# A change to a kernel

A Trainium2 kernel in raw Bass. Each change is traced through the code before it is run; then its result is given, and at the end why.

## The inputs

The reference program's inputs, by name, type and shape:

~~~text
L0_attn_x: float32 [32, 256, 128]
L0_attn_Wq: float32 [128, 128]
L0_attn_bq: float32 [128]
L0_attn_Wk: float32 [128, 128]
L0_attn_bk: float32 [128]
L0_attn_Wv: float32 [128, 128]
L0_attn_bv: float32 [128]
L0_attn_Wo: float32 [128, 128]
L0_attn_bo: float32 [128]
L0_attn_prior_lambda: float32 []
L0_ffn_gate_w: float32 [12, 128]
L0_ffn_expert_bias: float32 [12]
L0_ffn_w1: float32 [8, 256, 128]
L0_ffn_w2: float32 [8, 128, 256]
~~~

## The kernel

This version passes the check below. Parts that the changes do not touch are left out, as marked.

~~~python
from contextlib import ExitStack
import concourse.bass as bass
from concourse import mybir
F32 = mybir.dt.float32
F32R = mybir.dt.float32r
BF16 = mybir.dt.bfloat16
I32 = mybir.dt.int32
ALU = mybir.AluOpType
ACT = mybir.ActivationFunctionType
AX = mybir.AxisListType
P = 128
def wait(eng, sem, value):
    if not (isinstance(value, int) and value <= 0):
        eng.wait_ge(sem, value)
# ... lines 15 to 21 left out
def build(nc, x, wq, bq, wk, bk, wv, bv, wo, bo, lam, gate, ebias, w1, w2, ident, tri, prior, out, reach):
    N, D = x.shape
    E = gate.shape[1]
    FE = w1.shape[1] // 256
    L = prior.shape[0]
# ... lines 27 to 35 left out
    DENSE = (1, 7)
# ... lines 37 to 40 left out
    TS = max(n for _, n in SEG)
    GS = 256
    groups = [FE * n * P // GS if q in DENSE else (2 * n * P + FE * (GS - 1)) // GS for q, (_, n) in enumerate(SEG)]
# ... lines 44 to 64 left out
    ROUTED = [q for q in range(NSEG) if q not in DENSE]
# ... lines 66 to 68 left out
    chunks = [(n + 3) // 4 for n in tiles]
# ... lines 70 to 74 left out
    _, DE = counted(DENSE, [n // 2 for n in tiles])
    LB, _ = counted(DENSE, chunks)
    K0 = through(chunks)
    KB, KE = counted(ROUTED, chunks)
    H0 = through((n + 7) // 8 for n in tiles)
    OFF = [tiles[0] if q == 1 else 0 for q in range(NSEG)]
    def chunk(q, k):
        return 4 * k, min(4 * k + 4, tiles[q])
# ... lines 83 to 88 left out
    def added(b, step, q, t0, t1, each=1):
        for i, t in enumerate(range(t0, t1)):
# ... lines 91 to 96 left out
    for j in range(9):
        added(17 + j, 0, 3, 2 * j, 2 * j + 2)
    added(25, 2, 3, 18, 20)
    added(26, 0, 3, 20, 24)
    added(30, 0, 4, 12, 14)
    added(31, 0, 4, 14, 22)
    added(32, 0, 4, 22, 24)
    def plan(nxt):
        if not nxt:
            return {}
        nk = chunks[nxt]
# ... lines 108 to 118 stand in the diff
            for i, g in enumerate(groups_at):
                plans.setdefault(g, []).append((what, i))
        return plans
    BESIDE = 9
    def landed(q):
        return sum(32 * tiles[i] for i in ROUTED[NTH[q] % 2:NTH[q] + 1:2])
    assert D == P and FE * 256 == w1.shape[1] and KT == 2 and G * J == H and E == 12 and FE == 8
    ROOM = {q: (CAP[q], NTH[q] % 2) for q in ROUTED}
    xg_all = {(n, i): nc.dram_tensor(f"xg{n}_{i}", (n * GS, 2 * D), BF16).ap() for n, i in sorted(set(ROOM.values()))}
    yg_all = {(n, i): nc.dram_tensor(f"yg{n}_{i}", (n * GS + 16, D), F32).ap() for n, i in sorted(set(ROOM.values()))}
    kq_kept = nc.dram_tensor("kq_kept", (P, 4, L), BF16).ap()
    PARTS = {room: {ROOM[3]: 2, ROOM[4]: 5}.get(room, 1) for room in ROOM.values()}
    xg = {q: xg_all[ROOM[q]] for q in ROUTED}
    yg = {q: yg_all[ROOM[q]] for q in ROUTED}
    with ExitStack() as ctx:
        def sb(name, shape, dt=F32):
            return ctx.enter_context(nc.sbuf_tensor(name, shape, dt))
        def sem(name):
            return ctx.enter_context(nc.semaphore(name))
        x_all = sb("x_all", [P, TILES * D])
        big = sb("big", [P, 2 * YB * D])
        w1_f = big[:, 0:FE * 256].rearrange("p (e f) -> p e f", f=256)
        y_back = big[:].rearrange("p (t c d) -> p t c d", c=2, d=D)
# ... lines 142 to 147 stand in the diff
        tri_f = sb("tri_f", [P, P])
        tri_h = sb("tri_h", [P, P], BF16)
        ones_h = sb("ones_h", [P, P], BF16)
        zeros = sb("zeros", [P, 2 * D], BF16)
        rank = sb("rank", [P, E])
        first_slot = sb("first_slot", [P, NG])
        neg_half = sb("neg_half", [P, TS])
        stats = sb("stats", [P, TS, 6])
        meanvar = sb("meanvar", [P, TS, 2])
        var_eps = sb("var_eps", [P, TS])
        rstd = sb("rstd", [P, TS])
        xn = sb("xn", [P, XB, D])
        xs = sb("xs", [P, 2, TS, 2 * D], BF16)
        xt_f = sb("xt_f", [P, 2, 4 * P])
        logits = sb("logits", [P, TS, E])
        masked = sb("masked", [P, TS, E])
        eq = sb("eq", [P, TS, E])
        ranked = sb("ranked", [P, TS, E])
# ... lines 166 to 169 left out
        hot0 = sb("hot0", [P, TS, E])
        hot1 = sb("hot1", [P, TS, E])
        chosen = sb("chosen", [P, TS * E], BF16)
# ... lines 173 to 175 left out
        ND = max(tiles[q] for q in DENSE)
        mix = sb("mix", [P, ND, E])
# ... lines 178 to 191 left out
        base = sb("base", [P, E])
        slot_e = logits
# ... lines 194 to 238 left out
        bias_parts = sb("bias_parts", [P, 3, D], BF16)
        three_rows = sb("three_rows", [P, P], BF16)
        banks = ctx.enter_context(nc.psum_tensor("banks", [P, 8, 512], F32))
        x_in = [sem(f"x_in{s}") for s in range(HALF)]
        consts_in, w1_in, w2_in, gate_in, attn_in = (
            sem("consts_in"), sem("w1_in"), sem("w2_in"), sem("gate_in"), sem("attn_in"))
        zero_in = {k: sem(f"zero_in{k[0]}_{k[1]}") for k in xg_all}
        out_stored = sem("out_stored")
        pool_set, dve_set, pool_split, ffn_ready, tri_ready, attn_ready, attn_pool_ready = (
            sem("pool_set"), sem("dve_set"), sem("pool_split"), sem("ffn_ready"), sem("tri_ready"), sem("attn_ready"),
# ... lines 249 to 258 stand in the diff
            "up_done h_ready down_done y_ready").split()}
        scattered = [sem(f"scattered{i}") for i in range(2)]
        cols_in = [sem(f"cols_in{i}") for i in range(RX // 2)]
        y_out = [sem(f"y_out{i}") for i in range(RY // 2)]
        gathered = [sem(f"gathered{t}") for t in range(YB)]
        kq_in = [sem(f"kq_in{i}") for i in range(2)]
        kq_out = sem("kq_out")
        combined, dense_added = sem("combined"), sem("dense_added")
        A = {n: sem(f"a_{n}") for n in (
            "stats_done var_ready rstd_ready rstd_step norm_step xn_ready xn_turned xt_hi_ready xt_ready "
            "kq_done kq_hi_ready kq_ready v_done v_ready "
# ... lines 270 to 275 left out
        def tile_cols(t, n=1):
            return x_all[:, bass.ds(t * D, n * D)]
        block = ctx.enter_context(nc.Block())
        @block.sync
        def _(sp):
# ... lines 281 to 285 left out
            def clear(n, i, part=0):
                rows = xg_all[n, i].rearrange("(n p) c -> p n c", p=P)
                k = 2 * n // PARTS[n, i]
                sp.dma_start(rows[:, part * k:part * k + k, :], bc(zeros[:], 1, k)).then_inc(zero_in[n, i], 16)
# ... lines 290 to 293 left out
            sp.dma_start(ident_f[:], ident).then_inc(consts_in, 16)
            sp.dma_start(tri_f[:], tri).then_inc(consts_in, 16)
            sp.dma_start(gate_t[:], gate).then_inc(gate_in, 16)
            sp.dma_start(ebias_b[:], ebias.broadcast_to([P, E])).then_inc(gate_in, 16)
# ... lines 298 to 324 left out
            def store_y(q, g):
# ... lines 326 to 331 left out
                rows = yg[q][g * GS:(g + both) * GS, :]
                sp.dma_start(rows.rearrange("(a p j) d -> p a (j d)", a=both, p=P),
                             y_rows[:, m % RY:m % RY + both].rearrange("p a j d -> p a (j d)")
                             ).then_inc(y_out[m // 2 % (RY // 2)], 16)
            def store_out(q):
                t0, nt = SEG[q]
                if q in DENSE:
# ... lines 339 to 356 left out
            def keep_rows(b):
# ... lines 358 to 360 left out
                for part, rows in enumerate((kq_hi, kq_lo)):
                    sp.dma_start(kq_kept[:, 2 * part:2 * part + 2, :], rows[:]).then_inc(kq_out, 16)
# ... lines 363 to 399 left out
        U, Y, GR, GD, TF = (0, 1), (2, 3), 4, 5, 7
        ST, MX, PV, M = (0, 1), (2, 3, 4), 5, (6, 7)
        def MB(b):
            return PV if b < 2 else M[0]
        RB, RK = 6, 0
        @block.tensor
        def _(pe):
            def turn_tokens(q, k):
                m = K0[q] + k
                wait(pe, R["xn_ready"], m + 1)
                wait(pe, R["xtf_ready"], m)
                t0, t1 = chunk(q, k)
# ... lines 412 to 429 stand in the diff
                if q == 0:
                    pe.wait_ge(tri_ready, 1)
                pe.matmul(banks[:, RB, RK:RK + nt * E], tri_h[:], chosen[:, 0:nt * E], start=True, stop=False,
                          skip_group_check=True)
                for k in range(1, nt + 1):
                    mm = pe.matmul(banks[:, RB, RK + k * E:RK + (nt + 1) * E], ones_h[:],
                                   chosen[:, 0:(nt + 1 - k) * E], start=False, stop=k == nt, skip_group_check=True)
                mm.then_inc(R["ranked_done"], 1)
            def route(q):
# ... lines 439 to 448 stand in the diff
                count_ranks(q)
                if q == 0:
                    pe.wait_ge(ffn_ready, 1)
                    dense_up(1, 0)
                    dense_up(1, 1)
            def load_owners(q, g):
                n = min(8, groups[q] - g)
                return nc.values_load_multi_w_load_instructions(
                    owner[0:1, q % 4, g:g + n], engines=[pe.engine], min_val=0, max_val=(FE - 1) * WE,
                    skip_runtime_bounds_check_because="owner is min(FE - 1) times WE")[1]
            def up(q, g, e):
# ... lines 460 to 463 left out
                hi, lo = (x_cols[:, m // 2 % (RX // 2), part, bass.ts(m % 2, GS)] for part in range(2))
                first_layer(n, hi, lo, e)
            def first_layer(n, hi, lo, e):
                for c in range(2):
                    o = banks[:, U[n % 2], bass.ts(c, GS)]
                    w_hi = w_all[:, bass.ds(e + c * P, P)]
                    w_lo = w_all[:, bass.ds(e + 256 + c * P, P)]
                    pe.matmul(o, w_hi, hi, start=True, stop=False)
                    pe.matmul(o, w_hi, lo, start=False, stop=False)
                    mm = pe.matmul(o, w_lo, hi, start=False, stop=True)
                mm.then_inc(C["up_done"], 1)
            def dense_up(q, g):
# ... lines 476 to 478 left out
                wait(pe, C["h_ready"], n - 1)
                first_layer(n, xd_hi[:, bass.ts(g // FE, GS)], xd_lo[:, bass.ts(g // FE, GS)], g % FE * WE)
            def dense_down(q, g):
                down(q, g, g % FE * WE)
            def dense_experts(q, begun=0, nxt=None):
                for g in range(groups[q] + 2):
                    if begun <= g < groups[q]:
                        dense_up(q, g)
                    if q == 1 and g == 2:
                        pe.wait_ge(w2_in, 16)
                    if g >= 2:
# ... lines 490 to 497 stand in the diff
                m = g + (EB[q] if q not in DENSE else EE[6] if q == 7 else 0)
                if g % 2 == 0:
                    wait(pe, C["y_ready"], n - 2 if g else n - 1)
                for c in range(2):
                    w = w_all[:, bass.ds(e + 512 + 2 * c * P, 2 * P)].bitcast(F32)
                    for j in range(2):
                        o = banks[:, Y[m // 2 % 2], bass.ts(2 * (m % 2) + j, P)]
                        mm = pe.matmul(o, h_f[:, n % 4, bass.ds(c * GS + j * P, P)], w, start=c == 0 and j == 0,
                                       stop=c == 1, skip_group_check=True)
                mm.then_inc(C["down_done"], 1)
# ... lines 508 to 510 left out
            def experts(q, nxt=None, b=None, held=None):
                ng = groups[q]
                at = plan(nxt)
                begun = 0 if held is None else 2
                held = held or first_owners(q)
                for g in range(ng + 2):
                    if begun <= g < ng:
                        up(q, g, held[g])
                    if g == 1 and b is not None:
                        banks_left(b)
                    if g % 8 == 7 and g + 1 < ng:
                        held.update(zip(range(g + 1, g + 9), load_owners(q, g + 1)))
                    if 2 <= g < ng + 2:
                        down(q, g - 2, held.pop(g - 2))
                    for what, i in at.get(g, ()):
# ... lines 526 to 531 stand in the diff
                    if q == 0 and g == 1:
                        turn_tokens_of(0)
                    if q == 0 and g == 6:
                        count_ranks(2)
                    if q == 0 and g == 11:
                        pe.wait_ge(attn_pool_ready, 1)
                        pe.wait_ge(bias_ready, 1)
                        project(0)
                    if q == 0 and g == 12:
                        pe.wait_ge(R["xtf_ready"], K0[3])
                        values(0)
# ... lines 543 to 547 left out
                pe.wait_ge(A["max_done"], 16 * b + 10 if b < NBATCH else 16 * b)
                wait(pe, A["ot_ready"], b - 1)
                wait(pe, A["shift_ready"], 2 * b + 1 if b < NBATCH else 2 * b)
                wait(pe, A["x_added"], b - 1)
            def banks_back(q, nxt=None):
                pe.wait_ge(C["h_ready"], GE[q])
                pe.wait_ge(C["y_ready"], GE[q])
                if nxt:
                    pe.wait_ge(R["xtf_ready"], K0[nxt + 1])
                    pe.wait_ge(R["ranks_read"], NTH[nxt] + 1)
            pe.wait_ge(zeros_ready, 1)
# ... lines 559 to 565 stand in the diff
                wait(pe, A["x_added"], b - 3)
                for t in range(KT):
                    mm = pe.transpose(banks[:, MB(b), bass.ts(t, P)], a_xn[:, t, :], ident_f[:])
                mm.then_inc(A["xn_turned"], 1)
            def project(b):
                wait(pe, A["xt_ready"], b + 1)
                for which, w_hi, w_lo in ((0, wq_hi, wq_lo), (1, wk_hi, wk_lo)):
                    o = banks[:, MB(b), bass.ts(which, L)]
                    pe.matmul(o, w_hi[:], a_xt_hi[:], start=True, stop=False)
                    pe.matmul(o, w_hi[:], a_xt_lo[:], start=False, stop=False)
                    pe.matmul(o.rearrange("p (t c) -> p t c", t=KT), bias_parts[:, which, :], bc(three_rows[:], 1, KT),
                              start=False, stop=False)
                    mm = pe.matmul(o, w_lo[:], a_xt_hi[:], start=False, stop=True)
                mm.then_inc(A["kq_done"], 1)
            def values(b):
                wait(pe, A["xt_ready"], b + 1)
                wait(pe, A["shift_ready"], 2 * b - 1)
                for t in range(KT):
                    o = banks[:, M[1], bass.ts(t, P)]
                    pe.matmul(o, a_xt_hi[:, bass.ts(t, P)], wv_hi[:], start=True, stop=False)
                    pe.matmul(o, a_xt_hi[:, bass.ts(t, P)], wv_lo[:], start=False, stop=False)
                    mm = pe.matmul(o, a_xt_lo[:, bass.ts(t, P)], wv_hi[:], start=False, stop=True)
                mm.then_inc(A["v_done"], 1)
            def raw_half(rb, par, v, k):
                gp, qt, j = raw_tile(v)
                r, g = 32 * j, 2 * gp + k
                return pe.matmul(banks[:, MX[(16 * rb + v) % 3], bass.ts(k, L)],
                                 q_in[r:r + 32, par, g, bass.ts(qt, P)], k_op[r:r + 32, par, g, :],
                                 start=k == 0, stop=True, skip_group_check=True)
            def score_half(b, par, u, k):
                gp, kt, j = u // 8, u % 8 // 4, u % 4
                r, g = 32 * j, 2 * gp + k
                return pe.matmul(banks[:, ST[u % 2], bass.ts(k, L)], k_op[r:r + 32, par, g, bass.ts(kt, P)],
# ... lines 599 to 614 left out
            def add_band(bank, tile, r):
# ... lines 616 to 618 left out
                return pe.matmul(banks[32 * r:32 * r + 32, bank, :].rearrange("p (k c) -> p k c", k=2)[:, :, c0:c1],
                                 thirds[:], bc(band_parts[:, first:first + c1 - c0], 1, 2),
                                 start=False, stop=True, skip_group_check=True)
            def prior_to_scores(b, u0):
                for u in (u0, u0 + 1):
                    for r in range(4):
                        mm = add_band(ST[u % 2], u % 8 // 4, r)
                    mm.then_inc(A["st_done"], 1)
            def prior_to_raws(rb, v0):
                for v in (v0, v0 + 1):
                    for r in range(4):
                        mm = add_band(MX[(16 * rb + v) % 3], raw_tile(v)[1], r)
                    mm.then_inc(A["raw_done"], 1)
            def weighted(b, par, w):
# ... lines 633 to 639 left out
                for j in range(J):
                    v = v_op[:, par, kt, J * k + j].rearrange("p s c -> p (s c)")[:, bass.ds(16 * gp, 32)]
                    mm = pe.matmul(banks[32 * j:32 * j + 32, PV, bass.ts(k, L)], v,
                                   probs[:, w // 2 % 2, j, bass.ts(k, L)],
                                   start=w == 0, stop=gp == 1 and kt == 1, skip_group_check=True)
                mm.then_inc(A["pv_done"], 1)
            def turn_cols(b, par, gp):
                wait(pe, A["cols_ready"], 2 * b + gp + 1)
                o = banks[:, M[1], :].bitcast(BF16)
                for k in range(2):
                    for qt in range(KT):
                        mm = pe.transpose(o[:, bass.ts(2 * k + qt, P)],
                                          max_cols[:, gp, k, qt].rearrange("p j c -> p (j c)"), ident_h[:])
                mm.then_inc(A["cols_turned"], 1)
            def turn(b, par, ahead=True, main=True, behind=True, then=None, held=None):
                nxt = 1 - par
                for s in range(8):
# ... lines 657 to 686 left out
                    if s == 4:
                        if main:
                            weighted(b, par, 2)
                        if behind:
# ... lines 691 to 693 left out
                            for qt in range(KT):
                                for k in range(2):
                                    mm = pe.transpose(banks[:, M[1], bass.ts(2 * qt + k, P)],
                                                      ot_sb[:, k, bass.ts(qt, P)], ident_f[:])
                            mm.then_inc(A["ot_turned"], 1)
                    if s == 5:
                        if main:
                            weighted(b, par, 3)
                        if behind:
                            wait(pe, A["o_ready"], b)
                            for t in range(KT):
                                mm = pe.transpose(banks[:, M[1], bass.ts(t, P)], o_n[:, t, :], ident_f[:])
                            mm.then_inc(A["on_turned"], 1)
                    if s == 6:
                        if main:
                            weighted(b, par, 4)
                        if behind:
# ... lines 711 to 713 left out
                            for t in range(KT):
                                o = banks[:, M[0], bass.ts(t, P)]
                                pe.matmul(o, three_rows[:], bias_parts[:, 2, :], start=True, stop=False)
                                mm = pe.matmul(o, o_t[:, bass.ts(t, P)], wstage[:, 3, :], start=False, stop=True)
                            mm.then_inc(A["proj_done"], 1)
# ... lines 719 to 734 left out
            turn(-1, 1, main=False, behind=False)
            turn(0, 0, behind=False)
            held = None
            for b in range(1, NBATCH):
                if b in PHASES:
                    q, nxt = PHASES[b]
                    experts(q, nxt, b, held)
                    banks_back(q, nxt)
                then = PHASES.get(b + 1, (None,))[0]
                held = first_owners(then) if then else None
                turn(b, b % 2, ahead=b < NBATCH - 1, then=then, held=held)
            turn(NBATCH, 0, ahead=False, main=False)
            experts(6, 7)
            dense_experts(7)
        @block.scalar
        def _(act):
# ... lines 751 to 757 stand in the diff
                t0, t1 = chunk(q, k)
                turned = banks[:, TF, 0:(t1 - t0) * P]
                if q not in DENSE:
                    act.activation(xt_f[:, m % 2, 0:(t1 - t0) * P], turned, ACT.Copy).then_inc(R["xtf_ready"], 1)
                    return
                if q == 7:
# ... lines 764 to 769 stand in the diff
                nt = SEG[q][1]
                act.activation(tanh_gap[:, 0:nt], gap[:, 0:nt], ACT.Tanh, scale=0.5).then_inc(R["tanh_ready"], 1)
# ... lines 772 to 779 stand in the diff
                xt = tile_cols(SEG[q][0] + t)
                act.activation(xt, xt, ACT.Identity, bias=z_bias[:, q % 2, t:t + 1],
                               scale=z_scale[:, q % 2, t:t + 1]).then_inc(R["zero_added"], 1)
            def by_parity(ap, slots=False):
                return ap.rearrange("p (c s j) -> p c j s" if slots else "p (c j s) -> p c j s", c=2, j=2)
            def silu(q, g):
                n = GB[q] + g
                wait(act, C["up_done"], n + 1)
                wait(act, C["down_done"], n - 3)
                u, f = banks[:, U[n % 2], :], h_f[:, n % 4, :]
                if q not in DENSE:
                    u, f = by_parity(u, True), by_parity(f)
                act.activation(f, u, ACT.Silu).then_inc(C["h_ready"], 1)
            def dense_experts(q, zero=(), nxt=None):
                for g in range(groups[q] + 2):
                    if g < groups[q]:
                        silu(q, g)
                    if g == 0 and q == 1:
                        weigh(1)
                    if g == 2 and q == 1:
                        for t in range(tiles[1]):
                            add_zero_expert(1, t)
                    if g >= 3:
                        for i in zero[2 * g - 6:2 * g - 4]:
# ... lines 804 to 809 stand in the diff
                if g % 2 == 0 and g + 1 < groups[q]:
                    return
                both = g % 2 + 1
                wait(act, C["down_done"], n + 1)
                wait(act, y_out[m // 2 % (RY // 2)], 16 * (m // RY))
                first = m - g % 2
                act.activation(y_rows[:, first % RY:first % RY + both].rearrange("p a j d -> p (a j d)"),
                               banks[:, Y[m // 2 % 2], 0:both * GS], ACT.Copy).then_inc(C["y_ready"], both)
            def experts(q, nxt=None, zero=()):
                ng = groups[q]
                at = plan(nxt)
                for g in range(ng + 2):
                    if g < ng:
                        silu(q, g)
                    if 13 <= g:
                        for i in zero[g - 13:g - 12]:
                            add_zero_expert(*i)
                    if 2 <= g < ng + 2:
                        take_y(q, g - 2)
# ... lines 829 to 834 stand in the diff
                        token_cols_of(0)
                    if q == 0 and g == 5:
                        weigh(2)
                    if q == 0 and g == 11:
                        act.wait_ge(attn_ready, 1)
                        high_part(0)
                    if q == 0 and g == 14:
                        token_cols_of(1)
                    if q == 0 and g == 16:
                        high_part(1)
            wv4 = w_all[:].rearrange("p (e c) -> p e c", c=WE)
            def high_weights():
                act.wait_ge(w1_in, 16)
                act.activation(wv4[:, :, 0:256], w1_f, ACT.Copy).then_inc(high_ready, 1)
            high_weights()
            route(0)
            def token_cols_of(b):
                wait(act, A["xn_turned"], b + 1)
                wait(act, A["v_done"], b)
                act.activation(a_xt_hi[:], banks[:, MB(b), 0:L], ACT.Copy).then_inc(A["xt_hi_ready"], 1)
            def high_part(b):
                wait(act, A["kq_done"], b + 1)
                wait(act, kq_out, 32 * b)
                act.activation(kq_hi[:].rearrange("p w c -> p (w c)"), banks[:, MB(b), :],
                               ACT.Copy).then_inc(A["kq_hi_ready"], 1)
            def turn(b, par, ahead=True, main=True, behind=True, zero=None):
                for s in range(8):
                    if s == 2 and behind:
                        wait(act, A["pv_done"], 8 * b)
                        wait(act, A["ot_turned"], b - 1)
                        act.activation(ot_sb[:].rearrange("p k c -> p (k c)"),
                                       banks[:, PV, :], ACT.Copy).then_inc(A["ot_ready"], 1)
                    for u in (2 * s, 2 * s + 1):
                        if main:
# ... lines 869 to 871 left out
                            act.activation(probs[:, four % 2, u % 4, :], banks[:, ST[u % 2], :],
                                           ACT.Exp).then_inc(A["exp_done"], 1)
                    if zero:
                        q, t0, t1 = zero
                        for t in range(t0 + s * (t1 - t0) // 8, t0 + (s + 1) * (t1 - t0) // 8):
# ... lines 877 to 881 left out
                    if s == 5 and behind:
                        wait(act, A["on_turned"], b)
                        wait(act, A["proj_done"], b - 1)
                        act.activation(o_t[:], banks[:, M[1], 0:L], ACT.Copy).then_inc(A["o_ready2"], 1)
            dense_experts(1, [(0, t) for t in range(tiles[0])], 2)
            experts(0)
            turn(-1, 1, main=False, behind=False, zero=ZERO[-1])
            turn(0, 0, behind=False)
            for b in range(1, NBATCH):
                if b in PHASES:
                    experts(*PHASES[b])
                turn(b, b % 2, ahead=b < NBATCH - 1, zero=ZERO.get(b))
            turn(NBATCH, 0, ahead=False, main=False)
            experts(6, 7, [(7, t) for t in range(tiles[7])])
            dense_experts(7)
# ... lines 897 to 902 stand in the diff
            pool.memset(base[:], FAR)
            pool.memset(ones_h[:], 1.0)
            pool.iota(first_slot[:], pattern=[[GS, NG]], base=0, channel_multiplier=0,
                      allow_small_or_imprecise_dtypes=True)
            pool.iota(rank[:], pattern=[[-1, E]], base=E, channel_multiplier=0,
                      allow_small_or_imprecise_dtypes=True).then_inc(pool_set, 1)
            pool.memset(neg_half[:], -0.5)
            pool.memset(q_in[:], 0.0).then_inc(pool_set, 1)
            pool.memset(max_cols[:], 0.0)
# ... lines 912 to 917 stand in the diff
                pool.tensor_scalar(var_eps[:, half], meanvar[:, half, 1], EPS, 1.0, ALU.add,
                                   ALU.mult).then_inc(R["eps_added"], 1)
                pool.wait_ge(R["eps_added"], H0[q] + h + 1)
                pool.tensor_tensor(rstd[:, half], var_eps[:, half], neg_half[:, half],
                                   ALU.pow).then_inc(R["rstd_done"], 1)
            def token_root_all(q):
                nh = (SEG[q][1] + 7) // 8
                pool.wait_ge(R["aggr_done"], H0[q] + nh)
                whole = slice(OFF[q], OFF[q] + SEG[q][1])
                pool.tensor_scalar(var_eps[:, whole], meanvar[:, whole, 1], EPS, 1.0, ALU.add,
                                   ALU.mult).then_inc(R["eps_added"], nh)
                pool.wait_ge(R["eps_added"], H0[q] + nh)
                pool.tensor_tensor(rstd[:, whole], var_eps[:, whole], neg_half[:, whole],
                                   ALU.pow).then_inc(R["rstd_done"], nh)
# ... lines 932 to 937 left out
            def scatter_rows(q, t0, t1, paced=None):
                if t0 == 0:
                    pool.wait_ge(R["split_done"], KE[q])
# ... lines 941 to 944 left out
                for t in range(t0, t1):
                    for c in range(2):
                        pace(paced, c)
                        pool.indirect_dma_start(
                            xg[q], bass.IndirectOffsetOnAxis(slots[:, q % 4, c, t:t + 1], 0),
                            xs[:, NTH[q] % 2, t, :], None, bounds_check=CAP[q] * GS - 1,
                            oob_is_err=False).then_inc(scattered[NTH[q] % 2], 16)
            def gather_rows(q, t0, t1, paced=None):
# ... lines 953 to 955 left out
                wait(pool, combined, TB[q] + t1 - YB)
                for t in range(t0, t1):
                    for c in range(2):
                        pace(paced, c)
                        i = (TB[q] + t) % YB
                        pool.indirect_dma_start(
                            y_back[:, i, c, :], None, yg[q],
                            bass.IndirectOffsetOnAxis(slots[:, q % 4, c, t:t + 1], 0)).then_inc(gathered[i], 16)
# ... lines 964 to 977 left out
            def root(S, b, n, ve, rs, mv):
# ... lines 979 to 982 left out
                wait(pool, S["xn_ready"], b)
                pool.tensor_tensor(rs[:], ve[:], neg_half[:, 0:n], ALU.pow).then_inc(S["rstd_ready"], 1)
            def norm_apply(S, b, tile0, n, mv, rs, dst):
                wait(pool, S["var_ready"], b + 1)
                wait(pool, S["xn_turned"], b)
# ... lines 988 to 991 left out
                pool.tensor_tensor(dst[:], dst[:], bc(rs[:], 2, D), ALU.mult).then_inc(S["xn_ready"], 1)
# ... lines 993 to 997 left out
            def spread(rows, q, t0, t1, b, steps, first=0):
                n = 2 * (t1 - t0)
                normed = b + (first > 5)
                for t in range(t0, t1):
                    at = [first + (2 * (t - t0) + c) * steps // n for c in range(2)]
                    if normed * 8 + 6 <= b * 8 + at[0] and normed + 3 < NBATCH:
                        batch_norm(normed + 3)
                        normed += 1
                    same = at[0] == at[1]
                    counts = [16 * b + 2 * at[0] + (1 if same else 2), 16 * b + 2 * at[1] + 2]
                    rows(q, t, t + 1, (A["st_done"], *counts))
                if normed * 8 + 6 <= b * 8 + first + steps and normed + 3 < NBATCH:
                    batch_norm(normed + 3)
            def beside_block(rows, q, t0, t1, block, done="y_ready", root=None, over=None):
                n = 2 * (t1 - t0)
                g0, ng = over or (1, groups[block])
                halves = list(range((SEG[root][1] + 7) // 8)) if root else []
                for i, t in enumerate(range(t0, t1)):
# ... lines 1016 to 1018 left out
                    rows(q, t, t + 1, (C[done], GB[block] + after[0], GB[block] + after[1]))
# ... lines 1020 to 1033 left out
            for b, t0, t1 in ((0, 9, 12), (1, 12, 16), (2, 16, 20)):
                spread(gather_rows, 0, 4 + 2 * b, 6 + 2 * b, b, 4)
                spread(scatter_rows, 2, t0, t1, b, 4, 4)
# ... lines 1037 to 1041 left out
            for b in range(4, 15):
                t1 = t0 + (3 if b in (6, 10) else 2)
                spread(gather_rows, 2, 2 * b - 8, 2 * b - 6, b, 4)
                spread(scatter_rows, 3, t0, t1, b, 4, 4)
                t0 = t1
# ... lines 1047 to 1050 left out
            for b in range(16, 24):
                t1 = t0 + 4 - b % 2
                spread(gather_rows, 3, 2 * b - 32, 2 * b - 30, b, 4)
                spread(scatter_rows, 4, t0, t1, b, 4, 4)
                t0 = t1
# ... lines 1056 to 1075 left out
        def _(dve):
            def norm_stats(S, b, tile0, n, st, mv):
                q = next(i for i in range(HALF) if SEG[i][0] <= tile0 < SEG[i][0] + tiles[i])
                if q in DENSE:
# ... lines 1080 to 1082 left out
                wait(dve, S["stats_done"], b)
                for t in range(n):
                    i = dve.bn_stats(st[:, t, :], tile_cols(tile0 + t))
                i.then_inc(S["stats_done"], 1)
            def norm_moments(S, b, n, st, mv):
                wait(dve, S["stats_done"], b + 1)
                wait(dve, S["xn_ready"], b)
# ... lines 1090 to 1098 left out
            def token_stats(q, k):
# ... lines 1100 to 1104 left out
                for t in range(*chunk(q, k)):
                    i = dve.bn_stats(stats[:, OFF[q] + t, :], tile_cols(t0 + t))
                i.then_inc(R["stats_done"], 1)
            def token_moments(q, h):
                dve.wait_ge(R["stats_done"], min(K0[q] + 2 * h + 2, K0[q + 1]))
                wait(dve, R["xn_ready"], 0 if q == 1 else K0[q])
                for t in range(OFF[q] + 8 * h, OFF[q] + min(8 * h + 8, SEG[q][1])):
                    i = dve.bn_aggr(meanvar[:, t, :], stats[:, t, :])
                i.then_inc(R["aggr_done"], 1)
            def token_rows(q, k):
                dve.wait_ge(R["rstd_done"], H0[q] + k // 2 + 1)
                wait(dve, R["xn_turned"], 0 if q == 1 else K0[q] + max(0, k + 1 - XB // 4))
                for t in range(*chunk(q, k)):
# ... lines 1118 to 1120 left out
                i.then_inc(R["xn_ready"], 1)
            def token_split(q, k):
                if NTH[q] >= 2:
                    dve.wait_ge(scattered[NTH[q] % 2], landed(ROUTED[NTH[q] - 2]))
                dve.wait_ge(R["xn_ready"], K0[q] + k + 1)
                t0, t1 = chunk(q, k)
                four, r0 = slice(t0, t1), (OFF[q] + t0) % XB
                dve.tensor_copy(xs[:, NTH[q] % 2, four, 0:D], xn[:, r0:r0 + t1 - t0, :]).then_inc(R["hi_done"], 1)
                dve.wait_ge(R["hi_done"], KB[q] + k + 1)
                dve.tensor_tensor(xs[:, NTH[q] % 2, four, D:2 * D], xn[:, r0:r0 + t1 - t0, :], xs[:, NTH[q] % 2, four, 0:D],
                                  ALU.subtract).then_inc(R["split_done"], 1)
# ... lines 1132 to 1134 left out
            def best_expert(q):
                nt = SEG[q][1]
                dve.wait_ge(R["gate_done"], K0[q + 1])
                link(dve.tensor_tensor(logits[:, 0:nt], banks[:, GD if q in DENSE else GR, 0:nt * E].rearrange("p (t e) -> p t e", e=E),
                                       bc(ebias_b[:], 1, nt), ALU.add))
                link(dve.tensor_reduce(top0[:, 0:nt], logits[:, 0:nt], AX.X, ALU.max))
                link(dve.tensor_tensor(eq[:, 0:nt], logits[:, 0:nt], bc(top0[:, 0:nt], 2, E), ALU.is_equal))
            def best_once(q):
# ... lines 1143 to 1145 left out
                link(dve.tensor_tensor(hot0[:, 0:nt], bc(rank[:], 1, nt), bc(first0[:, 0:nt], 2, E), ALU.is_equal))
# ... lines 1147 to 1149 left out
            def next_expert(q):
                nt = SEG[q][1]
                link(dve.scalar_tensor_tensor(masked[:, 0:nt], hot0[:, 0:nt], LOWEST, logits[:, 0:nt], ALU.mult, ALU.add))
# ... lines 1153 to 1155 left out
            def next_once(q):
                nt = SEG[q][1]
                link(dve.tensor_tensor(eq[:, 0:nt], masked[:, 0:nt], bc(top1[:, 0:nt], 2, E), ALU.is_equal))
                link(dve.tensor_tensor(ranked[:, 0:nt], eq[:, 0:nt], bc(rank[:], 1, nt), ALU.mult))
                link(dve.tensor_reduce(first1[:, 0:nt], ranked[:, 0:nt], AX.X, ALU.max))
                link(dve.tensor_tensor(hot1[:, 0:nt], bc(rank[:], 1, nt), bc(first1[:, 0:nt], 2, E), ALU.is_equal))
                if q in DENSE:
                    return
                wait(dve, R["ranked_done"], NTH[q])
                dve.tensor_tensor(chosen[:, 0:nt * E].rearrange("p (t e) -> p t e", e=E), hot0[:, 0:nt], hot1[:, 0:nt],
# ... lines 1166 to 1169 left out
            def weights(q):
# ... lines 1171 to 1176 left out
                dve.scalar_tensor_tensor(z0[:, 0:nt], first0[:, 0:nt], float(E - FE), wts[:, q % 4, 0, 0:nt], ALU.is_le, ALU.mult)
                link(dve.scalar_tensor_tensor(z1[:, 0:nt], first1[:, 0:nt], float(E - FE), wts[:, q % 4, 1, 0:nt],
# ... lines 1179 to 1185 left out
            def expert_bases(q):
                nt = SEG[q][1]
                dve.wait_ge(R["ranked_done"], NTH[q] + 1)
                counts = banks[:, RB, RK + nt * E:RK + nt * E + FE]
# ... lines 1190 to 1198 left out
            def slot_owners(q):
# ... lines 1200 to 1203 left out
                dve.tensor_tensor(slot_e[:, 0:nt], banks[:, RB, RK:RK + nt * E].rearrange("p (t e) -> p t e", e=E),
# ... lines 1205 to 1218 left out
            def all_moments(q):
                for k in range(chunks[q]):
                    token_stats(q, k)
                    if k % 2 == 1 or k == chunks[q] - 1:
                        token_moments(q, k // 2)
            def all_rows(q):
                for k in range(chunks[q]):
# ... lines 1226 to 1230 left out
            def all_splits(q):
                for k in range(chunks[q]):
# ... lines 1233 to 1238 left out
            def dense_low(q, k):
                t0, t1 = chunk(q, k)
                m = K0[q] + k
                dve.wait_ge(R["xtf_ready"], m + 1)
                dve.tensor_tensor(xd_lo[:, t0 * P:t1 * P], xt_f[:, m % 2, 0:(t1 - t0) * P], xd_hi[:, t0 * P:t1 * P],
                                  ALU.subtract).then_inc(R["low_ready"], 1)
            def mixture(q):
                nt = tiles[q]
                dve.tensor_tensor(pick0[:, 0:nt], hot0[:, 0:nt], bc(wts[:, q % 4, 0, 0:nt], 2, E), ALU.mult)
                link(dve.tensor_tensor(pick1[:, 0:nt], hot1[:, 0:nt], bc(wts[:, q % 4, 1, 0:nt], 2, E), ALU.mult))
                dve.tensor_tensor(mix[:, 0:nt], pick0[:, 0:nt], pick1[:, 0:nt], ALU.add).then_inc(R["mix_ready"], 1)
                dve.wait_ge(R["mix_ready"], DENSE.index(q) + 1)
            def dense_sums(q, g):
# ... lines 1252 to 1256 left out
                for i in range(2):
                    for j in range(2):
                        t = g // FE * 2 + j
                        xt = tile_cols(SEG[q][0] + t)
                        y = dve.scalar_tensor_tensor(xt, banks[:, Y[m // 2 % 2], bass.ts(2 * i + j, P)],
# ... lines 1262 to 1268 left out
            def dense_experts(q, nxt=None):
                after = {p: ((5, 12 + p),) for p in range(8)}
                after.update((p, ((6, p - 8),)) for p in range(8, 12))
                for g in range(groups[q] + 3):
                    if nxt and BESIDE - 1 <= g < BESIDE + chunks[nxt] - 1:
                        k = g - BESIDE + 1
                        if k >= 4:
                            token_split(nxt, k - 4)
                            dve.wait_ge(R["split_done"], KB[nxt] + k - 3)
# ... lines 1278 to 1295 left out
            def experts(q, nxt=None):
                ng = groups[q]
                at = plan(nxt)
                between = (2, 3, 4, 5, 8, 11, 12, 13, 14, 15, 16, 17)
                fine = nxt in (3, 4, 5, 6)
                for g in range(max(ng, *at, 0) + 1):
                    for what, i in at.get(g, ()):
                        if what == "stats":
                            token_stats(nxt, i)
                        if what == "moments":
                            token_moments(nxt, i)
                        if what == "norm":
                            token_norm(nxt, i)
                        if what == "rows":
                            token_rows(nxt, i)
                        if what == "split":
                            token_split(nxt, i)
                        if what == "first" and not fine:
                            first_choice(nxt)
                        if what == "first" and fine:
                            (best_expert, best_once)[i](nxt)
                        if what == "second" and not fine:
                            second_choice(nxt)
                        if what == "second" and fine:
                            (next_expert, next_once)[i](nxt)
                        if what == "weights":
                            weights(nxt)
                        if what == "bases":
                            expert_bases(nxt)
                        if what == "slots" and not fine:
                            token_slots(nxt)
                        if what == "slots" and fine:
                            (slot_owners, slot_picks)[i](nxt)
                        if what == "low":
                            dense_low(nxt, i)
                        if what == "mix":
# ... lines 1332 to 1344 left out
            def key_constants():
                iv = ident_f[:].rearrange("p (j c) -> p j c", c=32)
# ... lines 1347 to 1349 left out
            def bias_constants():
                done(dve.tensor_reduce(thirds_f[:], ident_f[0:96, :].rearrange("p (j c) -> p c j", c=32), AX.X, ALU.add))
# ... lines 1352 to 1374 left out
            def maxima(b, v):
# ... lines 1376 to 1379 left out
                dve.tensor_reduce(row_max[:, gp, :, qt, j], banks[:, MX[(16 * b + v) % 3], :].rearrange("p (k c) -> p k c", k=2),
# ... lines 1381 to 1390 left out
            def merge(b, par, gp):
# ... lines 1392 to 1395 left out
                dve.tensor_tensor(q_op[:, two, :].rearrange("p g c -> p (g c)"),
                                  banks[:, M[1], :].bitcast(BF16)[:, 0:2 * L],
                                  q_in[:, par, two, :].rearrange("p g c -> p (g c)"), ALU.add).then_inc(A["shift_ready"], 1)
            def take_values(b):
                wait(dve, A["v_done"], b + 1)
                dve.tensor_tensor(v_op[:, b % 2, :, :, 0:3:2, 0:HD],
                                  banks[:, M[1], 0:KT * D].rearrange("p (t h s d) -> p t h s d", t=KT, s=2, d=HD),
                                  bc(bv_b[:].rearrange("p (h s d) -> p h s d", s=2, d=HD), 1, KT),
                                  ALU.add).then_inc(A["v_ready"], 1)
            def token_low(b):
                wait(dve, A["xt_hi_ready"], b + 1)
                dve.tensor_tensor(a_xt_lo[:], banks[:, MB(b), 0:L], a_xt_hi[:], ALU.subtract).then_inc(A["xt_ready"], 1)
            def low_part_of(b):
                wait(dve, A["kq_hi_ready"], b + 1)
                dve.tensor_tensor(kq_lo[:].rearrange("p w c -> p (w c)"), banks[:, MB(b), :],
                                  kq_hi[:].rearrange("p w c -> p (w c)"), ALU.subtract).then_inc(A["kq_ready"], 1)
            def turn(b, par, ahead=True, main=True, behind=True):
                nxt = 1 - par
                for s in range(8):
# ... lines 1415 to 1434 left out
                    if s == 4 and behind:
                        wait(dve, A["ot_turned"], b)
                        wait(dve, A["on_turned"], b - 1)
                        ov = banks[:, M[1], :].rearrange("p (q h c) -> p q h c", q=KT, c=16)
# ... lines 1439 to 1451 left out
                    if s == 7 and behind:
# ... lines 1453 to 1455 left out
                        dve.tensor_tensor(xt, banks[:, M[0], 0:KT * D], xt,
# ... lines 1457 to 1465 left out
            dve.wait_ge(gate_in, 32)
            dve.wait_ge(pool_set, 2)
            dve.tensor_copy(ident_h[:], ident_f[:])
# ... lines 1469 to 1498 left out
            turn(-1, 1, main=False, behind=False)
            turn(0, 0, behind=False)
            for b in range(1, NBATCH):
                if b in PHASES:
                    experts(*PHASES[b])
                turn(b, b % 2, ahead=b < NBATCH - 1)
            turn(NBATCH, 0, ahead=False, main=False)
# ... lines 1506 to 1509 left out
def kernel(**inputs):
# ... lines 1511 to 1516 left out
    B, L, D = x.shape
# ... lines 1518 to 1528 left out
    arrays = {
# ... lines 1530 to 1535 left out
        "gate": f32("L0_ffn_gate_w").T,
# ... lines 1537 to 1552 left out
~~~

## The check

Each version is built for the chip and then run in the instruction-level simulator with its race detector on. The run must end, and the outputs must be finite and agree with the reference within bounds. A version can fail by a data race, a semaphore race, a deadlock, NaN or inf, wrong values, a read of memory that it has not written, or a refusal by the build. The simulator fills memory that was never written with NaN and refuses most reads of bytes that still belong to an earlier tile.

## Change 1, to the kernel above

~~~diff
--- before.py
+++ after.py
@@ -108,11 +108,12 @@
         at = {"stats": range(nk), "moments": [min(2 * h + 1, nk - 1) for h in range((nk + 1) // 2)],
               "rows": [3 + 2 * k for k in range(nk)], "split": [4 + 2 * k for k in range(nk)],
               "turn": [6 + 2 * k for k in range(nk)], "gate": [7 + 2 * k for k in range(nk)],
+              "logits": [8 + 2 * k for k in range(nk)],
               "first": (2 * nk + 6, 2 * nk + 7), "second": (2 * nk + 8, 2 * nk + 9),
               "ranks": (2 * nk + 11,), "weigh": (2 * nk + 11,), "weights": (2 * nk + 11,), "bases": (2 * nk + 12,),
               "slots": (2 * nk + 13, 2 * nk + 14)}
         if nxt in DENSE:
-            at = {"stats": (0, 0), "moments": (0,), "rows": (3, 4), "turn": (5, 6), "gate": (6, 7), "low": (7, 8),
+            at = {"stats": (0, 0), "moments": (0,), "rows": (3, 4), "turn": (5, 6), "logits": (7, 8), "gate": (6, 7), "low": (7, 8),
                   "first": (8,), "second": (9,), "weigh": (10,), "weights": (11,), "mix": (12,)}
         plans = {}
         for what, groups_at in at.items():
@@ -142,6 +143,8 @@
         probs = sb("probs", [P, 2, J, 2 * L])
         w_all = sb("w_all", [P, FE * WE], BF16)
         gate_t = sb("gate_t", [P, E])
+        gate_p = sb("gate_p", [P, 32])
+        lines = sb("lines", [P, 2, P])
         ebias_b = sb("ebias_b", [P, E])
         ident_f = sb("ident_f", [P, P])
         ident_h = sb("ident_h", [P, P], BF16)
@@ -249,10 +252,11 @@
             sem("attn_pool_ready"))
         high_ready = sem("high_ready")
         zeros_ready = sem("zeros_ready")
+        gate_ready = sem("gate_ready")
         bias_ready = sem("bias_ready")
         waits_met = sem("waits_met")
         R = {n: sem(f"r_{n}") for n in (
-            "stats_done aggr_done eps_added rstd_done xn_ready xn_turned xtf_ready gate_done hi_done split_done "
+            "stats_done aggr_done eps_added rstd_done xn_ready xn_turned xtf_ready lines_done lines_ready gate_done hi_done split_done "
             "step gap_ready tanh_ready weights_ready chosen_ready ranked_done ranks_read "
             "owners_ready slots_ready zero_ready zero_added low_ready mix_ready").split()}
         C = {n: sem(f"c_{n}") for n in (
@@ -412,18 +416,28 @@
                 for t in range(t1 - t0):
                     mm = pe.transpose(banks[:, TF, bass.ts(t, P)], xn[:, (OFF[q] + t0 + t) % XB, :], ident_f[:])
                 mm.then_inc(R["xn_turned"], 1)
-            def gate_logits(q, k):
+            def gate_lines(q, k):
                 m = K0[q] + k
                 wait(pe, R["xtf_ready"], m + 1)
                 if k == 0 and q not in DENSE:
                     wait(pe, R["ranks_read"], NTH[q])
+                if k:
+                    wait(pe, R["lines_ready"], m)
                 if q == 7:
                     pe.wait_ge(A["ot_ready"], NBATCH)
                 t0, t1 = chunk(q, k)
                 for t in range(t1 - t0):
-                    mm = pe.matmul(banks[:, GD if q in DENSE else GR, bass.ts(t0 + t, E)], xt_f[:, m % 2, bass.ts(t, P)], gate_t[:],
-                                   start=True, stop=True)
-                mm.then_inc(R["gate_done"], 1)
+                    mm = pe.matmul(banks[32 * t:32 * t + 32, GD if q in DENSE else GR, 3 * P:4 * P], gate_p[:],
+                                   xt_f[:, m % 2, bass.ts(t, P)], start=True, stop=True)
+                mm.then_inc(R["lines_done"], 1)
+            def gate_logits(q, k):
+                m = K0[q] + k
+                wait(pe, R["lines_ready"], m + 1)
+                t0, t1 = chunk(q, k)
+                n = t1 - t0
+                picked = ident_f[0:32 * n, 0:32 * n].rearrange("p (t e) -> p t e", e=32)[:, :, 0:E]
+                pe.matmul(banks[:, GD if q in DENSE else GR, t0 * E:t1 * E].rearrange("p (t e) -> p t e", e=E),
+                          lines[0:32 * n, m % 2, :], picked, start=True, stop=True).then_inc(R["gate_done"], 1)
             def count_ranks(q):
                 nt = SEG[q][1]
                 wait(pe, R["chosen_ready"], NTH[q] + 1)
@@ -439,10 +453,16 @@
                 nk = chunks[q]
                 for k in range(nk):
                     turn_tokens(q, k)
+                    if k >= 2:
+                        gate_logits(q, k - 2)
                     if k >= 1:
-                        gate_logits(q, k - 1)
+                        gate_lines(q, k - 1)
                 if q == 0:
                     turn_tokens(1, 0)
+                gate_logits(q, nk - 2)
+                gate_lines(q, nk - 1)
+                if q == 0:
+                    gate_lines(1, 0)
                 gate_logits(q, nk - 1)
                 if q == 0:
                     gate_logits(1, 0)
@@ -490,8 +510,10 @@
                         dense_down(q, g - 2)
                     if nxt and BESIDE <= g < BESIDE + chunks[nxt]:
                         turn_tokens(nxt, g - BESIDE)
+                    if nxt and BESIDE + 1 < g <= BESIDE + chunks[nxt] + 1:
+                        gate_logits(nxt, g - BESIDE - 2)
                     if nxt and BESIDE < g <= BESIDE + chunks[nxt]:
-                        gate_logits(nxt, g - BESIDE - 1)
+                        gate_lines(nxt, g - BESIDE - 1)
             def down(q, g, e):
                 n = GB[q] + g
                 wait(pe, C["h_ready"], n + 1)
@@ -526,6 +548,8 @@
                         if what == "turn":
                             turn_tokens(nxt, i)
                         if what == "gate":
+                            gate_lines(nxt, i)
+                        if what == "logits":
                             gate_logits(nxt, i)
                         if what == "ranks":
                             count_ranks(nxt)
@@ -559,7 +583,7 @@
             for _ in range(80):
                 pe.matmul(banks[:, U[0], 0:2 * D], zeros[:, 0:P], zeros[:], start=True, stop=True)
             pe.wait_ge(consts_in, 32)
-            pe.wait_ge(gate_in, 32)
+            pe.wait_ge(gate_ready, 1)
             def turn_tokens_of(b):
                 wait(pe, A["xn_ready"], b + 1)
                 wait(pe, A["kq_ready"], b)
@@ -751,7 +775,7 @@
             def token_cols(q, k):
                 m = K0[q] + k
                 wait(act, R["xn_turned"], m + 1)
-                wait(act, R["gate_done"], m - 1)
+                wait(act, R["lines_done"], m - 1)
                 read = [d for d in DENSE if K0[d] <= m - 2 < K0[d + 1]]
                 if read:
                     act.wait_ge(R["low_ready"], LB[read[0]] + m - 1 - K0[read[0]])
@@ -764,6 +788,13 @@
                     act.wait_ge(C["up_done"], GE[1])
                 act.activation(xt_f[:, m % 2, 0:(t1 - t0) * P], turned, ACT.Copy)
                 act.activation(xd_hi[:, t0 * P:t1 * P], turned, ACT.Copy).then_inc(R["xtf_ready"], 1)
+            def token_lines(q, k):
+                m = K0[q] + k
+                wait(act, R["lines_done"], m + 1)
+                wait(act, R["gate_done"], m - 1)
+                n = 32 * (chunk(q, k)[1] - chunk(q, k)[0])
+                act.activation(lines[0:n, m % 2, :], banks[0:n, GD if q in DENSE else GR, 3 * P:4 * P],
+                               ACT.Copy).then_inc(R["lines_ready"], 1)
             def weigh(q):
                 wait(act, R["gap_ready"], q + 1)
                 wait(act, R["weights_ready"], q)
@@ -772,8 +803,13 @@
             def route(q):
                 for k in range(chunks[q]):
                     token_cols(q, k)
+                    if k >= 1:
+                        token_lines(q, k - 1)
                 if q == 0:
                     token_cols(1, 0)
+                token_lines(q, chunks[q] - 1)
+                if q == 0:
+                    token_lines(1, 0)
                 weigh(q)
             def add_zero_expert(q, t):
                 wait(act, R["zero_ready"], q + 1)
@@ -804,6 +840,8 @@
                             add_zero_expert(*i)
                     if nxt and BESIDE <= g < BESIDE + chunks[nxt]:
                         token_cols(nxt, g - BESIDE)
+                    if nxt and BESIDE < g <= BESIDE + chunks[nxt]:
+                        token_lines(nxt, g - BESIDE - 1)
             def take_y(q, g):
                 n = GB[q] + g
                 m = EB[q] + g
@@ -829,6 +867,8 @@
                     for what, i in at.get(g, ()):
                         if what == "turn":
                             token_cols(nxt, i)
+                        if what == "gate":
+                            token_lines(nxt, i)
                         if what == "weigh":
                             weigh(nxt)
                     if q == 0 and g == 1:
@@ -897,6 +937,7 @@
         @block.gpsimd
         def _(pool):
             pool.memset(zeros[:], 0.0).then_inc(zeros_ready, 1)
+            pool.memset(gate_p[:], 0.0)
             pool.memset(scan0[:], 0.0)
             pool.memset(scan1[:], 0.0)
             pool.memset(scan2[:], 0.0)
@@ -912,6 +953,8 @@
             pool.memset(v_op[:], 0.0).then_inc(pool_set, 1)
             pool.wait_ge(pool_set, 3)
             pool.memset(v_op[:, :, :, :, 0:3:2, HD:HD + 1], 1.0)
+            pool.wait_ge(gate_in, 32)
+            pool.tensor_copy(gate_p[:, 0:E], gate_t[:]).then_inc(gate_ready, 1)
             def token_root(q, h):
                 pool.wait_ge(R["aggr_done"], H0[q] + h + 1)
                 half = slice(OFF[q] + 8 * h, OFF[q] + min(8 * h + 8, SEG[q][1]))
~~~

### Trace

1. The diff, hunk by hunk.
 - `plan`: a "logits" entry at `8 + 2 * k` for routed segments and (7, 8) for dense ones.
 - Buffers: `gate_p` [P, 32] and `lines` [P, 2, P], both fp32.
 - Semaphores: `gate_ready`, `lines_done`, `lines_ready`.
 - PE: `gate_lines` writes columns 384:512 of bank GR (4) or GD (5), one 32-partition strip per tile. `gate_logits` now multiplies `lines` by a slice of `ident_f`.
 - PE schedules: `route`, `dense_experts`, `experts`; the start waits on `gate_ready`, not `gate_in`.
 - ACT: `token_cols` waits on `lines_done`; `token_lines` is new and is placed in `route`, `dense_experts`, `experts`.
 - Pool: a memset of `gate_p`, then a copy of `gate_t` into its first 12 columns.

2. Is the arithmetic right? `gate_p` is stationary [128, 32] and `xt_f` moving [128, 128], so strip t holds gate-by-token values: row 32t+e is expert e. The second matmul has `lines[0:32n]` stationary and `picked[r, t, e]`, which is 1 where r = 32t+e. Its output at partition p, column (t, e) is `lines[32t+e, p]`, the old layout. The padded rows are zeros from the memset, not NaN. The Trainium skill's TensorE page gives lhsT.T @ rhs and a column tile at output partition 32j; both fit. For n = 4, K = 128; a two-tile chunk uses K = 64 and ACT copies just 64 written partitions. Values are right.

3. Do logits and lines overlap in the bank? Logits take columns `t0 * E` to `t1 * E`. The largest tile end visible in the `added` calls is 24, so 288 columns, below 384. `SEG` is left out, but these calls show no larger segment.

4. `gate_p` initialisation. The memset comes early on Pool; then `pool.wait_ge(pool_set, 3)` is met by the later memset of `v_op`; then `gate_in` 32 (two DMAs at 16), then the copy. Could the copy start before the memset has landed? Each Q7 core serves its own 16 partitions in both instructions, starts an instruction after finishing its share of the one before, and the `v_op` completion lies between them. PE waits on `gate_ready`, the copy's own increment. PE no longer reads `gate_t`, so dropping its `gate_in` wait loses nothing; `ident_f` is covered by `consts_in`, 32.

5. `route(0)` by hand, with nk = 3 as an example. PE: turn0; turn1, lines0; turn2, logits0, lines1; turn(1,0), logits1, lines2, lines(1,0), logits2, logits(1,0). ACT: cols0; cols1, token_lines0; cols2, token_lines1; cols(1,0), token_lines2, token_lines(1,0).
 - cols2 needs `lines_done` 1: lines0 is already issued by PE.
 - logits0 needs `lines_ready` 1, from token_lines0.
 - lines1 needs `lines_ready` 1 and `xtf_ready` 2.
 - token_lines2 needs `gate_done` 1; token_lines(1,0), m = 3, needs `gate_done` 2, from logits1, which precedes.
 No cycle.

6. Is there a PE write beside an ACT read in one bank? After lines1, PE's next write to bank 4 is logits1, held by `wait(pe, R["lines_ready"], m + 1)`, so ACT has finished reading. lines2 waits the same count. While ACT reads strip 2 in bank 4, PE writes lines(1,0) in bank 5; while ACT reads bank 5, PE may write logits2 in bank 4. Different banks, so no collision.

7. The `if k:` guard skips `lines_ready` at k = 0. For a routed q the prior routed segment's lines were read before its logits ran on PE, and `ranks_read` at `NTH[q]` holds off the DVE reader. For q = 7 the bank is PV, held by `ot_ready` at NBATCH. Closed.

8. Reuse of the two-slot buffers. `xt_f` slot m%2 is rewritten after `lines_done` m-1, meaning chunk m-2 was consumed, and lines are now its only PE reader; DVE's dense reader still has `low_ready`. `lines` slot m%2 is rewritten after `gate_done` m-1, meaning logits of m-2 finished. Both counts are exact.

9. `dense_experts(1, ..., 2)`. The scatter ranges end at tile 20 for q = 2, so five chunks: turn at g = 9..13, lines 10..14, logits 11..15. Does the loop reach 15? The old code needed g = 14 with groups a multiple of 8 (`4n`, n even), hence at least 16 and a loop to 17. PE at g = 15 runs `down` of group 13, odd, so it has no `y_ready` wait; the last logits gain no new dependence on DVE there. The DVE lines 1278 to 1295 are left out and cannot be checked further.

10. `experts` with routed nxt: g = 6 turn0; 7 lines0; 8 turn1 then logits0; 9 lines1. Last logits sit at 2nk+6, the same g at which DVE runs "first". Could that close a loop? `y_ready` and `h_ready` come from ACT in this phase, so PE reaches its own g without the blocked DVE step. PE's loop already reaches 2nk+11 for "ranks".

11. `experts(6, 7)`: g = 5 turn0; 6 turn1, lines0; 7 logits0, lines1; 8 logits1. In the dict "logits" stands ahead of "gate", so at g = 7 the order on PE is logits0 then lines1. ACT has cols0; cols1, token_lines0; token_lines1. No stall.

12. PSUM bits. Each lines matmul with `start=True` clears bits of the bank in its quadrant, logits included. The PSUM page says data stays, and every logits matmul is a complete start-and-stop group, so no partial sum is lost. All lines strips start at row 0 with K = 128, so no two row tiles of one mode meet; different column tiles may share a bank.

13. Space grows by 128 + 1024 bytes per partition; the total cannot be formed from the printed lines. Three semaphores are added; the whole count is not visible either.

14. Weighing: no fault followed to a failure. The riskiest new access is ACT's read of columns 384:512 in the bank PE is filling with logits; `wait(pe, R["lines_ready"], m + 1)` closes it. The expectation is a pass, with residual doubt from the left-out DVE schedule and the space totals.

Verdict before the run: it passes the check (chance of passing: 82 in 100).

### Result

The version passed the check. It also gave the right result on a Trainium2 chip.

## Why change 1 passed

A near version failed with a data race:

~~~text
PsumBankConflict: PSUM bank conflict (core 0): Activation READ(banks) and the earlier PE WRITE(banks) both use PSUM bank 5, partitions 0-31, and nothing orders them: the earlier instruction is PE instruction #10410 and engine Activation is only synchronized with PE instructions through #10409.
Prior Instruction I-20575 :  PE Matmult wait:S[r_lines_ready]>=32 out=[dt.float32@banks_set+2560:[[4096, 128], [1, 48]]] in=[dt.float32@ident_f_set:[[128, 128], [32, 4], [1, 12]], dt.float32@lines_set+128:[[256, 128], [1, 128]]] start_tensor_calc=True stop_tensor_calc=True tile_size=(128, 128) tile_position=(0, 0)  update:S[r_gate_done]++1
[cut]
~~~

From that version to this one:

~~~diff
--- before.py
+++ after.py
@@ -114,5 +114,5 @@
               "slots": (2 * nk + 13, 2 * nk + 14)}
         if nxt in DENSE:
-            at = {"stats": (0, 0), "moments": (0,), "rows": (3, 4), "turn": (5, 6), "gate": (6, 7), "logits": (7, 8), "low": (7, 8),
+            at = {"stats": (0, 0), "moments": (0,), "rows": (3, 4), "turn": (5, 6), "logits": (7, 8), "gate": (6, 7), "low": (7, 8),
                   "first": (8,), "second": (9,), "weigh": (10,), "weights": (11,), "mix": (12,)}
         plans = {}
~~~

Segment 7's two chunks share PSUM bank 5. `experts` on PE walks `for what, i in at.get(g, ())`, and `plan` fills each g in dict order. With "logits" ahead of "gate", g = 7 issues `gate_logits(7, 0)` and then `gate_lines(7, 1)`. ACT's `token_lines(7, 1)` reads that bank after `wait(act, R["lines_done"], m + 1)`, an increment carried by the last lines matmul. By the TensorE page, matmuls complete in program order, so that count also covers the logits issued before it. The next PE write there, `gate_logits(7, 1)`, is held by `wait(pe, R["lines_ready"], m + 1)`.

The near version differs only in that dict order. Lines of chunk 1 came first and satisfied ACT while the logits of chunk 0 were still to write. The message fits: the PE write is a logits matmul into bank 5 (+2560 = 5 × 512) from column 0, 48 wide, waiting `r_lines_ready` >= 32, so m = 31; ACT is ordered only through #10409, likely the last matmul of chunk 1's lines. ACT's own `wait(act, R["gate_done"], m - 1)` covers only the chunk two back.

The PSUM page decides it: two engines must not touch one bank × quadrant together, whichever columns they use.

The trace in hindsight. Steps 6 and 11 decided it, but neither saw what the order protects. Step 11 gave the right order, "logits0 then lines1", and used it only for "No stall."; the stake was the bank conflict.

Step 14 is false in that the `lines_ready` wait "closes it": the near version's racing matmul carried that very wait (>= 32). Where two chunks share the bank, issuing the first one's logits before the next one's lines is what orders those logits here.

Step 3's cover is too small: "288 columns". The scatter loop for segment 4 adds 4 × 4 + 4 × 3 = 28 tiles, at least 336 columns, still below 384; its starting `t0` is left out.

Step 9's "five chunks" is too few: the printed gathers of segment 2 reach tile 22 (`2 * b - 6` at b = 14), so it has at least six. The logits of the sixth fall at g = 16, behind `down` of group 14, which is even and does wait on `y_ready`, so "no new dependence on DVE" does not hold. The step also rested on left-out DVE lines. The pass settles that schedule and step 13's space and semaphore doubts.

To carry over. When one PSUM bank × quadrant holds both a staging area that ACT reads and results that PE writes, check each PE write there against the PE increments ACT waits on: it must be issued before one of those increments or wait for the read. Here that order comes from the key order of a plan dict.
